# A change to a kernel

A Trainium2 kernel in Tile. Each change is traced through the code before it is run; then its result is given, and at the end why.

## The inputs

From the reference program:

~~~python
kernel_name = 'mk_recurrent_d1_jaxref_r8_f6554f'
_drawn_inputs = setup_inputs
def setup_inputs(seed: int=0):
    np.random.seed(seed)
    _w = jnp.asarray
    def _L0_attn_setup():
        import jax, jax.numpy as jnp
        import numpy as np
        B, L, D = (2, 256, 256)
        H, G, E = (16, 4, 128)
        KV = H // G
        OUT = D
        key = jax.random.key(seed)
        ks = jax.random.split(key, 12)
        s_in = 1.0 / np.sqrt(D)
        s_o = 1.0 / np.sqrt(H * E)
        return {'x': jax.random.normal(ks[0], (B, L, D), jnp.float32), 'Wq': jax.random.normal(ks[1], (D, H * E), jnp.float32) * s_in, 'bq': jnp.zeros((H * E,), jnp.float32), 'Wk': jax.random.normal(ks[2], (D, KV * E), jnp.float32) * s_in, 'bk': jnp.zeros((KV * E,), jnp.float32), 'Wv': jax.random.normal(ks[3], (D, KV * E), jnp.float32) * s_in, 'bv': jnp.zeros((KV * E,), jnp.float32), 'Wo': jax.random.normal(ks[4], (H * E, OUT), jnp.float32) * s_o, 'bo': jnp.zeros((OUT,), jnp.float32), 'gamma': jnp.ones((OUT,), jnp.float32), 'beta': jnp.zeros((OUT,), jnp.float32)}
    _L0_attn_in = _L0_attn_setup()
    def _L0_ffn_setup():
        import jax, jax.numpy as jnp
        import numpy as np
        HIDDEN = 256
        INTER = 1024
        BATCH, LOCAL_SEQ = (2, 512)
        key = jax.random.key(seed)
        k1, k2, k3 = jax.random.split(key, 3)
        h_shard = jax.random.normal(k1, (BATCH, LOCAL_SEQ, HIDDEN), dtype=jnp.float32)
        w_gate_up = jax.random.normal(k2, (2 * INTER, HIDDEN), dtype=jnp.float32) * 0.02
        w_down = jax.random.normal(k3, (HIDDEN, INTER), dtype=jnp.float32) * 0.02
        return {'h_shard': h_shard, 'w_gate_up': w_gate_up, 'w_down': w_down}
    _L0_ffn_in = _L0_ffn_setup()
    _d = {'L0_attn_x': _L0_attn_in['x'], 'L0_attn_Wq': _L0_attn_in['Wq'], 'L0_attn_bq': _L0_attn_in['bq'], 'L0_attn_Wk': _L0_attn_in['Wk'], 'L0_attn_bk': _L0_attn_in['bk'], 'L0_attn_Wv': _L0_attn_in['Wv'], 'L0_attn_bv': _L0_attn_in['bv'], 'L0_attn_Wo': _L0_attn_in['Wo'], 'L0_attn_bo': _L0_attn_in['bo'], 'L0_attn_gamma': _L0_attn_in['gamma'], 'L0_attn_beta': _L0_attn_in['beta'], 'L0_ffn_w_gate_up': _L0_ffn_in['w_gate_up'], 'L0_ffn_w_down': _L0_ffn_in['w_down']}
    _x0 = _d['L0_attn_x']
    _d['L0_attn_x'] = jax.random.normal(jax.random.fold_in(jax.random.key(seed), 1), (4, 512, 256), dtype=_x0.dtype)
    del _x0
    return _d
def setup_inputs(seed=0):
    import zlib
    import numpy as np
    out = dict(_drawn_inputs(seed))
    spreads = {'L0_attn_bq': (0.0, 0.8),
     'L0_attn_bk': (0.0, 0.8),
     'L0_attn_bv': (0.0, 0.8),
     'L0_attn_bo': (0.0, 0.8),
     'L0_attn_gamma': (1.0, 0.6),
     'L0_attn_beta': (0.0, 0.8)}
    factors = {'L0_attn_Wq': 8.0,
     'L0_attn_Wk': 8.0,
     'L0_attn_Wv': 8.0,
     'L0_attn_Wo': 8.0,
     'L0_ffn_w_gate_up': 2.798}
    for name, (base, spread) in spreads.items():
        noise = np.random.default_rng([zlib.crc32(name.encode()), seed]).standard_normal(out[name].shape)
        drawn = base * np.exp(spread * noise) if base else spread * noise
        out[name] = jnp.asarray(drawn.astype(out[name].dtype))
    for name, factor in factors.items():
        out[name] = (out[name] * factor).astype(out[name].dtype)
    return out
~~~

## The kernel

This version passes the check below. Lines that stand in the diff are not repeated here, as marked.

~~~python
import math
from contextlib import ExitStack, contextmanager, nullcontext
import concourse.bass as bass
import concourse.tile as tile
from concourse import mybir
from concourse.bass import ds, ts
from concourse.masks import make_identity
from concourse._compat import with_exitstack
F32 = mybir.dt.float32
F32R = mybir.dt.float32r
AF = mybir.ActivationFunctionType
ALU = mybir.AluOpType
PSUM = bass.MemoryType.PSUM
DRAM = bass.MemoryType.DRAM
P = 128
# ... lines 16 to 24 stand in the diff
    tc: tile.TileContext,
    x: bass.AP,
    wq: bass.AP,
    bqT: bass.AP,
    wk: bass.AP,
    bkT: bass.AP,
    wv: bass.AP,
    bvT: bass.AP,
    wo: bass.AP,
    bo: bass.AP,
    gamma: bass.AP,
    beta: bass.AP,
    wguT: bass.AP,
    wdT: bass.AP,
    out: bass.AP,
):
    nc = tc.nc
    B, L, D = x.shape
    E = bqT.shape[0]
    H = bqT.shape[1]
    KV = bkT.shape[1]
    G = H // KV
    INTER = wdT.shape[0]
    NT = L // P
    ND = D // P
    NI = INTER // P
    assert E == P and L == 512 and KV * E == 512 and G == 4 and ND == 2
    SCALE = 1.0 / math.sqrt(E)
    const = ctx.enter_context(tc.tile_pool(name="const", bufs=1))
    work = ctx.enter_context(tc.tile_pool(name="work", bufs=2))
    psum = ctx.enter_context(tc.tile_pool(name="psum", bufs=2, space=PSUM))
    dram = ctx.enter_context(tc.tile_pool(name="dram", bufs=1, space=DRAM))
    latest = {}
    @contextmanager
    def behind(*keys):
        with ExitStack() as stack:
            for k in keys:
                for ins in latest[k]:
                    stack.enter_context(tc.issue_after(ins.ins))
            yield
    def pair(tag, bufs, name, n=512):
        return work.tile([P, 2, n], F32R, tag=tag, bufs=bufs, name=name)
    def split_psum(dst, src, bias=None):
        hi, lo = dst[:, 0], dst[:, 1]
        if bias is None:
            first = nc.scalar.copy(hi, src)
            second = nc.vector.tensor_tensor(lo, src, hi.bitcast(F32), ALU.subtract)
        else:
            first = nc.scalar.activation(hi, src, AF.Identity, bias=bias)
            second = nc.vector.scalar_tensor_tensor(lo, src, bias, hi.bitcast(F32), ALU.add, ALU.subtract)
        return first, second
    def product(out_ap, lhs, rhs, first, last, **kw):
        nc.tensor.matmul(out_ap, lhs[0], rhs[0], start=first, stop=False, **kw)
        nc.tensor.matmul(out_ap, lhs[0], rhs[1], start=False, stop=False, **kw)
        nc.tensor.matmul(out_ap, lhs[1], rhs[0], start=False, stop=last, **kw)
    mhalf = const.tile([P, NT], F32, name="mhalf")
    nc.gpsimd.memset(mhalf, -0.5)
    warm = const.tile([P, 1], F32, name="warm")
    nc.scalar.activation(warm, mhalf[:, 0:1], AF.Silu)
    def split_sbuf(dst, src, hi_on, lo_on):
        if hi_on is nc.scalar:
            nc.scalar.copy(dst[0], src)
        else:
            hi_on.tensor_scalar(dst[0], src, 1.0, 1.0, ALU.mult, ALU.mult)
        lo_on.tensor_tensor(dst[1], src, dst[0].bitcast(F32), ALU.subtract)
    def load_w(name, views, hi_on=None, lo_on=None):
        st = work.tile([P, 1024], F32, tag="stage", bufs=2, name=f"st_{name}")
        at = 0
        for v in views:
            n = math.prod(v.shape[1:])
            dst = st[:, ds(at, n)]
            if len(v.shape) == 3:
# ... lines 97 to 119 stand in the diff
    gu_v = wguT.rearrange("(c p) (u f) -> c p u f", p=P, u=2)
    wd_v = wdT.rearrange("(f p) n -> p f n", p=P)
    wq_v = wq.rearrange("(c p) (r g e) -> c g p r e", p=P, r=G, g=KV)
    wo_v = wo.rearrange("(r g e) n -> g e r n", r=G, g=KV)
    xs = {0: load_x(0)}
    st_first = work.tile([P, ND, 2, 2, P], F32, tag="stage", bufs=2, name="st_gu0")
    def load_first(f):
        for c in range(ND):
            nc.sync.dma_start(st_first[:, c, :, f], gu_v[c][:, :, ts(f, P)])
    for t in range(0, NT, 2):
# ... lines 130 to 136 stand in the diff
            split_sbuf((v[:, 0, c, :, f], v[:, 1, c, :, f]), st_first[:, c, :, f], nc.scalar, lo_on or nc.gpsimd)
    ident = const.tile([P, P], F32, name="ident")
    make_identity(nc, ident)
    warm_up = psum.tile([P, P], F32, tag="y0", bufs=1, name="warm_up")
    for _ in range(16):
        nc.tensor.transpose(warm_up, ident, ident)
    mv = const.tile([P, B, NT, 2], F32, name="mv")
    rstd = const.tile([P, B, NT], F32, name="rstd")
    def moments(dst, src, name):
        st = work.tile([P, nc.vector.BN_STATS_DIM], F32, tag="st", bufs=4, name=name)
        nc.vector.bn_stats(st, src)
        nc.vector.bn_aggr(dst, st)
    def inverse_root(dst, var):
        nc.vector.tensor_scalar(dst, var, EPS, 1.0, ALU.add, ALU.mult)
        nc.gpsimd.tensor_tensor(dst, dst, mhalf[:, : dst.shape[1]], ALU.pow)
    def stats(b, t0, t1):
        for t in range(t0, t1):
            moments(mv[:, b, t], xs[b][:, t], f"st_{b}_{t}")
        inverse_root(rstd[:, b, t0:t1], mv[:, b, t0:t1, 1])
    xT_dram = [dram.tile([P, ND, 2, L], F32, tag=f"xT{b}", name=f"xT_dram_{b}") for b in range(B)]
    fin_dram = [dram.tile([P, NT, 3, D], F32, tag=f"fin{b}", name=f"fin_dram_{b}") for b in range(B)]
    w_dram = {(k, g): dram.tile([P, 2, 1024], F32, tag=f"w{k}{g}", name=f"w_dram_{k}{g}") for k in "qo" for g in range(KV)}
    def normed(b, t):
        xn = work.tile([P, D], F32, tag="xn", bufs=2, name=f"xn_{b}_{t}")
        nc.vector.tensor_scalar(
            xn, xs[b][:, t], mv[:, b, t, 0:1], rstd[:, b, t : t + 1], ALU.subtract, ALU.mult
        )
        nc.sync.dma_start(fin_dram[b][:, t, 0], xn)
        return xn
# ... lines 166 to 174 stand in the diff
        for c in range(ND):
            dst = xT[b][c][:, :, ds(t * P, 2 * P)]
            latest["xT"] = split_psum(dst, pt[:, c].rearrange("p k q -> p (k q)"))
        if t + 2 == NT:
            for c in range(ND):
                nc.sync.dma_start(xT_dram[b][:, c], xT[b][c].bitcast(F32))
    def reload(b):
        xT[b] = [pair("xT", 2, f"xT_{b}_{c}_again") for c in range(ND)]
        for c in range(ND):
            nc.sync.dma_start(xT[b][c].bitcast(F32), xT_dram[b][:, c])
    def x_pair(b, c):
        return xT[b][c][:, 0], xT[b][c][:, 1]
    stats(0, 0, 1)
    stats(0, 1, 2)
    stats(0, 2, 3)
    stats(0, 3, 4)
    transposed(0, 0)
    split_first(0)
    transposed(0, 2)
    split_first(1)
    wgu = [w_first]
    mask = const.tile([P, L], F32, name="mask")
    nc.gpsimd.memset(mask, 0.0)
    for r in range(G):
        nc.gpsimd.affine_select(
            out=mask[ts(r, S), ds(L - S, S)],
            in_=mask[ts(r, S), ds(L - S, S)],
            compare_op=ALU.is_ge,
            fill=MASK / SCALE,
            base=0,
            pattern=[[-1, S]],
            channel_multiplier=1,
        )
    for s in range(1, 4):
        with behind("xT"):
            wgu.append(
                load_w(
                    f"gu{s}",
                    [gu_v[c][:, :, ts(s, 256)] for c in range(ND)],
                    nc.scalar,
                    nc.gpsimd if s == 2 else nc.vector,
                )
            )
    for b in range(1, B):
        xs[b] = load_x(b)
    wd = [load_w(f"d{s}", [wd_v[:, ts(s, 4)]]) for s in range(2)]
    bq_sb = const.tile([P, H], F32, name="bq_sb")
    bk_sb = const.tile([P, KV], F32, name="bk_sb")
    bv_sb = const.tile([P, KV], F32, name="bv_sb")
    bo_sb = const.tile([P, D], F32, name="bo_sb")
    gb_sb = work.tile([P, 2, D], F32, tag="q0", bufs=2, name="gb_sb")
    gamma_sb, beta_sb = gb_sb[:, 0], gb_sb[:, 1]
    nc.sync.dma_start(gamma_sb, gamma.partition_broadcast(P))
    nc.sync.dma_start(beta_sb, beta.partition_broadcast(P))
    nc.sync.dma_start(bk_sb, bkT)
# ... lines 230 to 245 stand in the diff
    def gate_up(b, f):
        nonlocal n_ff, places
# ... lines 248 to 257 stand in the diff
            for u in range(2):
                for c in range(ND):
                    at = c * 512 + u * 256 + (f % 2) * P
                    hi, lo = x_pair(b, c)
                    product(
                        ps[u][:, ts(m, n)],
                        (w[:, 0, ds(at, P)], w[:, 1, ds(at, P)]),
                        (hi[:, ts(m, n)], lo[:, ts(m, n)]),
                        m == 0 and c == 0,
# ... lines 267 to 273 stand in the diff
            places = h_tiles(b)
        hT = next(places)
        nc.scalar.copy(hT[:, 0], h)
        nc.vector.tensor_tensor(hT[:, 1], h, hT[:, 0].bitcast(F32), ALU.subtract)
        inner[b, f] = hT
    def down(b, t):
        pd = psum.tile([P, D], F32, tag=f"y{t % 2}", bufs=1, name=f"pd_{b}_{t}")
        for f in range(NI):
            hT = inner[b, f][:, :, ts(t, P)]
            w = wd[f // 4][:, :, ts(f % 4, D)]
            product(pd, (hT[:, 0], hT[:, 1]), (w[:, 0], w[:, 1]), f == 0, f == NI - 1)
        g = work.tile([P, 3, D], F32, tag="gate", bufs=2, name=f"gate_{b}_{t}")
        latest.setdefault("gate", []).append(nc.scalar.activation(g[:, 0], pd, AF.Silu))
        eng = nc.gpsimd if b + 1 < B else nc.vector
        eng.tensor_tensor(g[:, 1], g[:, 0], gamma_sb, ALU.mult)
# ... lines 289 to 305 stand in the diff
        k = pair("k", 3, f"kT_{b}_{g}")
        split_psum(k, pk, bk_sb[:, g : g + 1])
        kT[b, g] = k
# ... lines 309 to 315 stand in the diff
                pv,
                (xp[0][:, ts(t, P)], xp[1][:, ts(t, P)]),
                (wv_sb[:, 0, ts(c, 512)], wv_sb[:, 1, ts(c, 512)]),
# ... lines 319 to 355 stand in the diff
        if i == 0:
# ... lines 357 to 363 stand in the diff
                (k[:, 0, :seen], k[:, 1, :seen]),
                True,
                True,
            )
        pr = p[:, t, :seen]
        nc.vector.tensor_tensor_reduce(
            pr,
            ps[:, :seen],
            mask[:, L - seen :],
            scale=-SCALE,
            scalar=HIGHEST,
            op0=ALU.add,
            op1=ALU.min,
            accum_out=least[:, r : r + 1],
        )
        with behind("gate") if (b, g, i) == (0, 0, 0) else nullcontext():
            exp = nc.scalar.activation(
                pr,
                pr,
                AF.Exp,
                bias=least[:, r : r + 1],
                scale=-1.0,
                accum_out=total[:, r : r + 1],
            )
# ... lines 388 to 395 stand in the diff
                normalized(b, g, i, k)
    def normalized(b, g, i, t):
# ... lines 398 to 447 stand in the diff
        first = g == 0 and r == 0 and i < 2
        if first:
            acc[b, i] = psum.tile([P, 2, D], F32, tag=f"y{i}", bufs=1, name=f"py_{b}_{i}")
        py = acc[b, i % 2][:, i // 2]
        c = ctxT[b, g, i]
        product(
            py,
            (c[:, 0, ts(r, P)], c[:, 1, ts(r, P)]),
            (wos[b * KV + g][:, 0, ts(r, D)], wos[b * KV + g][:, 1, ts(r, D)]),
            first,
            g == KV - 1 and r == G - 1,
            skip_group_check=True,
        )
        if g == KV - 1 and r == G - 1:
            if b not in ys:
                ys[b] = work.tile([P, NT, D], F32, tag="stage", bufs=2, name=f"y_{b}")
            nc.vector.tensor_tensor(ys[b][:, i], py, bo_sb, ALU.add)
    def activated(b, tiles):
        t0, t1 = min(tiles), max(tiles) + 1
        nc.scalar.activation(ys[b][:, t0:t1], ys[b][:, t0:t1], AF.Gelu)
    fin = {}
    def load_fin(b, t, tag="gate"):
        fin[b, t] = work.tile([P, 3, D], F32, tag=tag, bufs=2, name=f"fin_{b}_{t}")
        nc.sync.dma_start(fin[b, t], fin_dram[b][:, t])
    def finished(b, t, last):
        y = ys[b][:, t]
        f = fin.pop((b, t))
        (nc.vector if last else nc.gpsimd).tensor_tensor(y, y, f[:, 0], ALU.add)
        moments(mv2[:, b, t], y, f"st2_{b}_{t}")
        rs = work.tile([P, 1], F32, tag="rs2", name=f"rs2_{b}_{t}")
        inverse_root(rs, mv2[:, b, t, 1:2])
        nc.vector.scalar_tensor_tensor(y, y, mv2[:, b, t, 0:1], f[:, 1], ALU.subtract, ALU.mult)
        nc.vector.scalar_tensor_tensor(y, y, rs, f[:, 2], ALU.mult, ALU.add)
        nc.sync.dma_start(out[b].rearrange("(t p) d -> t p d", p=P)[t], y)
    for b in range(1, B):
        with behind("xT"):
            stats(b, 0, NT)
    wk_sb = load_w("k", [wk.rearrange("(c p) n -> p c n", p=P)])
    wv_sb = load_w("v", [wv.rearrange("(c p) n -> p c n", p=P)])
    def load_group(kind, ph):
        b, g = divmod(ph, KV)
        to = wqs if kind == "q" else wos
        if b == 0:
            views = [wq_v[c, g] for c in range(ND)] if kind == "q" else [wo_v[g]]
# ... lines 492 to 508 stand in the diff
            if b > 0 and f < NT:
                down(b - 1, f)
            if b + 1 < B:
                if f in (3, 5):
                    transposed(b + 1, f - 3)
                if b + 2 == B and f == NI - 1:
# ... lines 515 to 560 stand in the diff
    def finished_behind(b, t):
# ... lines 562 to 635 stand in the diff
    L0_attn_bq,
    L0_attn_Wk,
    L0_attn_bk,
    L0_attn_Wv,
    L0_attn_bv,
    L0_attn_Wo,
    L0_attn_bo,
    L0_attn_gamma,
    L0_attn_beta,
    L0_ffn_w_gate_up,
    L0_ffn_w_down,
):
    import numpy as _np
    import concourse.bacc as _bacc
    from concourse.bass_utils import run_bass_kernel_spmd as _run
    given = {
        "x": L0_attn_x,
        "wq": L0_attn_Wq,
        "bqT": _np.asarray(L0_attn_bq).reshape(-1, P).T,
        "wk": L0_attn_Wk,
        "bkT": _np.asarray(L0_attn_bk).reshape(-1, P).T,
        "wv": L0_attn_Wv,
        "bvT": _np.asarray(L0_attn_bv).reshape(-1, P).T,
        "wo": L0_attn_Wo,
        "bo": L0_attn_bo,
        "gamma": L0_attn_gamma,
        "beta": L0_attn_beta,
        "wguT": _np.asarray(L0_ffn_w_gate_up).T,
        "wdT": _np.asarray(L0_ffn_w_down).T,
    }
    nc = _bacc.Bacc("TRN2", target_bir_lowering=False, num_devices=1, dynamic_dma_scratch_size=1024)
    arrays, args = {}, []
    for name, a in given.items():
        a = _np.ascontiguousarray(a)
        arrays[f"in_{name}_dram"] = a
        args.append(
            nc.dram_tensor(f"in_{name}_dram", a.shape, mybir.dt.from_np(a.dtype), kind="ExternalInput").ap()
        )
    shape = arrays["in_x_dram"].shape
    args.append(nc.dram_tensor("out_0_dram", shape, F32, kind="ExternalOutput").ap())
    with tile.TileContext(nc, schedule_with_timeline_sim=True) as tc:
        kernel_body(tc, *args)
    r = _run(nc, [arrays], core_ids=[0])
    return r.results[0]["out_0_dram"]
~~~

## The check

Each version is built for the chip and then run in the instruction-level simulator with its race detector on. The run must end, and the outputs must be finite and agree with the reference within bounds. A version can fail by a data race, a semaphore race, a deadlock, NaN or inf, wrong values, a read of memory that it has not written, or a refusal by the build. The simulator fills memory that was never written with NaN and refuses most reads of bytes that still belong to an earlier tile. Tile gives a tile its slot at its first write; tiles of one tag take their slots in the order in which the code first writes them, while other ready work may be reordered; a deadlock over slots is found when the kernel is built.

## Change 1, to the kernel above

~~~diff
--- before.py
+++ after.py
@@ -16,9 +16,8 @@
 EPS = 1e-5
 S = 32
 MASK = -1e9
-AHEAD = 3
+ON_DVE = ((1, 1), (3, 2), (3, 3))
 HIGHEST = 3.4028235e38
-TUNE = {'a0': 0.119, 'a1': 0.3, 's0': 0.673, 's1': 0.335, 't0': 0.293, 't1': 0.231, 'w0': 0.519, 'w1': 0.5, 'o0': -0.076, 'o1': 0.537, 'gelu_at': (0, 1), 'gelu_pos': 0.0, 'fin_g': 1, 'fin_pos': 0.616, 'gelu_behind': 'ctx', 'qd': (1, 2, 1, 0), 'l0': 0.295, 'l1': 0.095, 'l2': 0.234, 'end': {'tab': -1.229, 'T1': 0.136, 'W1': 0.362, 'T0': 0.1, 'W0': 1.019, 'Ob': 0.072, 'Obs': 0.05, 'O1': 0.6, 'O1s': 0, 'O0': 1.0199999999999998, 'key': 'ctx', 'keyb': 'pT', 'G3': 0.1, 'F3': 0.101, 'Gb': 0.5, 'Fb': 0.65, 'vec': True}}
 @with_exitstack
 def kernel_body(
     ctx: ExitStack,
@@ -97,23 +96,22 @@
                 dst = dst.rearrange("p (a n) -> p a n", a=v.shape[1])
             nc.sync.dma_start(dst, v)
             at += n
-        w = work.tile([P, 2, 1024], F32R, tag="w", bufs=10, name=f"w_{name}")
+        w = work.tile([P, 2, 1024], F32R, tag="w", bufs=12, name=f"w_{name}")
         n = 512
         for k in range(1024 // n):
             split_sbuf(
                 (w[:, 0, ts(k, n)], w[:, 1, ts(k, n)]), st[:, ts(k, n)], hi_on or nc.gpsimd, lo_on or nc.gpsimd
             )
         return w
-    p_tiles = [const.tile([P, NT, L], F32, name=f"p{k}") for k in range(2)]
-    p_first = [const.tile([P, NT, P], F32, name=f"pf{k}") for k in range(2)]
-    def clear(p, n):
+    p_tiles = [const.tile([P, NT, (i + 1) * P], F32, name=f"p{i}") for i in range(NT)]
+    def clear(i):
         for t in range(NT - 1):
-            nc.gpsimd.memset(p[:, t, ds(n - P + (t + 1) * S, P - (t + 1) * S)], 0.0)
+            nc.gpsimd.memset(p_tiles[i][:, t, ds(i * P + (t + 1) * S, P - (t + 1) * S)], 0.0)
     def load_x(b):
         if b < 2:
             t = work.tile([P, NT, D], F32, tag="xT", bufs=2, name=f"x_{b}")
         else:
-            t = p_tiles[0][:, ts(b - 2, 2)].rearrange("p a n -> p (a n)").rearrange("p (t d) -> p t d", d=D)
+            t = p_tiles[NT - 1][:, ts(b - 2, 2)].rearrange("p a n -> p (a n)").rearrange("p (t d) -> p t d", d=D)
         if b > 0:
             nc.sync.dma_start(t, x[b].rearrange("(t p) d -> p t d", p=P))
         return t
@@ -130,7 +128,7 @@
         for k in range(2):
             nc.sync.dma_start(xs[0][:, t + k], x[0, ts(t + k, P)])
         load_first(t // 2)
-    w_first = work.tile([P, 2, 1024], F32R, tag="w", bufs=10, name="w_gu0")
+    w_first = work.tile([P, 2, 1024], F32R, tag="w", bufs=12, name="w_gu0")
     def split_first(f, lo_on=None):
         v = w_first.rearrange("p s (c u f n) -> p s c u f n", c=ND, u=2, f=2)
         for c in range(ND):
@@ -166,9 +164,9 @@
     xT = {}
     def transposed(b, t):
         if t == 0:
-            xT[b] = [pair("pt", 4, f"xT_{b}_{c}") for c in range(ND)]
+            xT[b] = [pair("pt", 5, f"xT_{b}_{c}") for c in range(ND)]
         xn = [normed(b, t), normed(b, t + 1)]
-        pt = psum.tile([P, ND, 2, P], F32, tag="t", bufs=2, name=f"pxt_{b}_{t}")
+        pt = psum.tile([P, ND, 2, P], F32, tag="s", bufs=2, name=f"pxt_{b}_{t}")
         for c in range(ND):
             for k in range(2):
                 nc.tensor.transpose(pt[:, c, k], xn[k][:, ts(c, P)], ident)
@@ -230,16 +228,29 @@
     nc.sync.dma_start(bq_sb, bqT)
     nc.sync.dma_start(bv_sb, bvT)
     nc.sync.dma_start(bo_sb, bo.partition_broadcast(P))
-    ff_tags = [("s", 2), ("s", 2), ("t", 2), ("t", 2), ("mm", 1), ("c", 1)]
+    banks = psum.tile([P, G, 2, 2 * P], F32, tag="c", bufs=1, name="banks")
     def h_tiles(b):
-        if b % 2 == 0 or b + 1 == B:
-            for k in range(2 if b % 2 == 0 else 1):
-                t = work.tile([P, G, 2, L], F32R, tag="q", bufs=2, name=f"hq_{b}_{k}")
-                yield from (t[:, r] for r in range(G))
+        def in_q():
+            t = work.tile([P, 3, 2, L], F32R, tag="q", bufs=2, name=f"hq_{b}")
+            yield from (t[:, k] for k in range(3))
+        def in_k(n):
+            yield from (pair("k", 3, f"hk_{b}_{k}") for k in range(n))
+        def in_w(n):
+            for m in range(n):
+                t = work.tile([P, 2, 2, L], F32R, tag="w", bufs=12, name=f"hw_{b}_{m}")
+                yield from (t[:, k] for k in range(2))
+        if b == 0:
+            yield from in_q()
+            yield from in_k(2)
+            yield from in_q()
+        elif b % 2:
+            yield from in_w(2) if b + 1 < B else in_q()
+            yield from in_q() if b + 1 < B else in_k(1)
+            yield from in_k(1) if b + 1 < B else in_w(2)
         else:
-            yield from (pair("k", 3, f"hk_{b}_{k}") for k in range(3))
-        if b % 2:
-            yield from (pair("v", 5, f"hv_{b}_{k}") for k in range(5))
+            yield from in_q()
+            yield from in_k(1)
+            yield from in_w(2)
     n_ff = 0
     places = None
     inner = {}
@@ -248,10 +259,12 @@
         ps = []
         w = wgu[f // 2]
         for u in range(2):
-            tags = ff_tags if b + 1 < B else ff_tags[:4]
-            tag, bufs = tags[n_ff % len(tags)]
+            k = n_ff % (G + 2 if b + 1 < B else G)
             n_ff += 1
-            ps.append(psum.tile([P, L], F32, tag=tag, bufs=bufs, name=f"pg_{b}_{f}_{u}"))
+            if k < G:
+                ps.append(banks[:, k].rearrange("p a n -> p (a n)"))
+            else:
+                ps.append(psum.tile([P, L], F32, tag="s", bufs=2, name=f"pg_{b}_{f}_{u}"))
         parts = 2 if (b, f) == (0, 0) else 1
         n = L // parts
         for m in range(parts):
@@ -267,7 +280,7 @@
                         c == ND - 1,
                         skip_group_check=parts > 1,
                     )
-        h = work.tile([P, L], F32, tag="ctx", bufs=2, name=f"h_{b}_{f}")
+        h = work.tile([P, L], F32, tag="ctx", bufs=3, name=f"h_{b}_{f}")
         nc.scalar.activation(h, ps[0], AF.Silu)
         nc.vector.tensor_tensor(h, h, ps[1], ALU.mult)
         if f == 0:
@@ -289,17 +302,14 @@
         eng.tensor_tensor(g[:, 2], g[:, 0], beta_sb, ALU.mult)
         eng.tensor_tensor(g[:, 2], g[:, 2], xs[b][:, t], ALU.add)
         nc.sync.dma_start(fin_dram[b][:, t, 1:], g[:, 1:])
-    kT, vv, qT, probs, pT, ctxT = {}, {}, {}, {}, {}, {}
+    kT, qT, probs, pT, ctxT = {}, {}, {}, {}, {}
     wqs, wos = {}, {}
-    q0, k0 = {}, {}
-    banks = ["mm", "c"]
-    def free_bank():
-        banks.append(banks.pop(0))
-        return banks[-1]
+    q0, k0, vr = {}, {}, {}
+    v_dram = [dram.tile([KV, L, 2, E], F32, tag=f"v{b}", name=f"v_dram_{b}") for b in range(B)]
     def whole(dst, t):
         nc.gpsimd.tensor_tensor(dst, t[:, 0].bitcast(F32), t[:, 1].bitcast(F32), ALU.add)
     def keys(b, g):
-        pk = psum.tile([P, L], F32, tag=free_bank(), bufs=1, name=f"pk_{b}_{g}")
+        pk = psum.tile([P, L], F32, tag="s", bufs=2, name=f"pk_{b}_{g}")
         for c in range(ND):
             at = c * 512 + g * E
             product(pk, (wk_sb[:, 0, ds(at, E)], wk_sb[:, 1, ds(at, E)]), x_pair(b, c), c == 0, c == ND - 1)
@@ -309,7 +319,7 @@
         k0[b, g] = work.tile([P, P], F32, tag="k0", bufs=2, name=f"k0_{b}_{g}")
         whole(k0[b, g], k[:, :, :P])
     def values(b, t):
-        pv = psum.tile([P, KV * E], F32, tag=free_bank(), bufs=1, name=f"pv_{b}_{t}")
+        pv = psum.tile([P, KV * E], F32, tag="s", bufs=2, name=f"pv_{b}_{t}")
         for c in range(ND):
             xp = x_pair(b, c)
             product(
@@ -319,37 +329,40 @@
                 c == 0,
                 c == ND - 1,
             )
-        v = pair("v", 5, f"v_{b}_{t}")
+        v = pair("pt", 5, f"v_{b}_{t}")
         split_psum(v, pv)
-        vv[b, t] = v
+        nc.sync.dma_start(
+            v_dram[b][:, ts(t, P)].rearrange("g p s e -> p s g e"),
+            v.bitcast(F32).rearrange("p s (g e) -> p s g e", g=KV),
+        )
+    def values_beside(b, g, h):
+        n = L // S // 2
+        vr[b, g, h] = work.tile([P, n, 2, E], F32R, tag="w", bufs=12, name=f"vr_{b}_{g}_{h}")
+        for r in range(G):
+            nc.sync.dma_start(
+                vr[b, g, h][ts(r, S)].rearrange("p c s e -> p c (s e)").bitcast(F32),
+                v_dram[b][g, ts(h, L // 2)].rearrange("(c k) s e -> k c (s e)", k=S),
+            )
     def queries(b, g, r):
         h = r * KV + g
-        pq = psum.tile([P, L], F32, tag=free_bank(), bufs=1, name=f"pq_{b}_{h}")
+        pq = psum.tile([P, L], F32, tag="s", bufs=2, name=f"pq_{b}_{h}")
         w = wqs[b * KV + g]
         for c in range(ND):
             at = c * 512 + r * E
             product(pq, (w[:, 0, ds(at, E)], w[:, 1, ds(at, E)]), x_pair(b, c), c == 0, c == ND - 1)
         if r == 0:
-            qT[b, g] = work.tile([P, 2, L // S, G, S], F32R, tag="q", bufs=2, name=f"qT_{b}_{g}")
+            qT[b, g] = work.tile([P, 2, L // S - NT, G, S], F32R, tag="q", bufs=2, name=f"qT_{b}_{g}")
             q0[b, g] = work.tile([P, NT, G, S], F32, tag="q0", bufs=2, name=f"q0_{b}_{g}")
-        q = qT[b, g][:, :, :, r]
-        split_psum(q, pq.rearrange("p (t n) -> p t n", n=S), bq_sb[:, h : h + 1])
-        whole(q0[b, g][:, :, r], q[:, :, :NT])
+        pq = pq.rearrange("p (t n) -> p t n", n=S)
+        nc.scalar.activation(q0[b, g][:, :, r], pq[:, :NT], AF.Identity, bias=bq_sb[:, h : h + 1])
+        split_psum(qT[b, g][:, :, :, r], pq[:, NT:], bq_sb[:, h : h + 1])
     def scores(b, g, i, t):
-        n = (i + 1) * P
         seen = i * P + (t + 1) * S
         k = kT[b, g]
         if t == 0:
-            if (b, g, i) in steps[-3:]:
-                p = work.tile([P, NT, n], F32, tag="w", bufs=10, name=f"p_{b}_{g}_{i}")
-                clear(p, n)
-            elif i == 0:
-                p = p_first[(b * KV + g) % 2]
-            else:
-                p = p_tiles[steps.index((b, g, i)) % 2][:, :, L - n :]
-            least = work.tile([P, NT], F32, tag="least", bufs=3, name=f"least_{b}_{g}_{i}")
-            total = work.tile([P, NT], F32, tag="total", bufs=3, name=f"total_{b}_{g}_{i}")
-            probs[b, g, i] = p, least, total
+            least = work.tile([P, NT], F32, tag="least", bufs=4, name=f"least_{b}_{g}_{i}")
+            total = work.tile([P, NT], F32, tag="total", bufs=4, name=f"total_{b}_{g}_{i}")
+            probs[b, g, i] = p_tiles[i], least, total
         p, least, total = probs[b, g, i]
         r = t
         ps = psum.tile([P, L], F32, tag="s", bufs=2, name=f"ps_{b}_{g}_{i}_{t}")
@@ -357,7 +370,7 @@
             q = q0[b, g][:, t].rearrange("p r n -> p (r n)")
             nc.tensor.matmul(ps[:, :seen], q, k0[b, g][:, :seen], start=True, stop=True)
         else:
-            q = qT[b, g][:, :, i * NT + t].rearrange("p s r n -> p s (r n)")
+            q = qT[b, g][:, :, (i - 1) * NT + t].rearrange("p s r n -> p s (r n)")
             product(
                 ps[:, :seen],
                 (q[:, 0], q[:, 1]),
@@ -388,8 +401,6 @@
         if r == 0:
             latest["exp"] = []
         latest["exp"].append(exp)
-        if (b, g) == (B - 1, KV - 1):
-            latest[f"exp{i}"] = latest["exp"]
         if t == G - 1:
             latest["dve"] = [nc.vector.reciprocal(total, total)]
             for k in range(NT):
@@ -398,50 +409,47 @@
         p, _, total = probs[b, g, i]
         pr = p[:, t, : i * P + (t + 1) * S]
         latest["pool"] = [nc.gpsimd.tensor_scalar(pr, pr, total[:, t : t + 1], 1.0, ALU.mult, ALU.mult)]
-        if moved(b, g, i):
-            if t == 0:
-                turned[b, g, i] = work.tile([P, NT, i + 1, NT, S], F32, tag="w", bufs=10, name=f"pu_{b}_{g}_{i}")
-            u = turned[b, g, i]
-            nc.vector.transpose(u[:, :, :, t], p[:, t].rearrange("p (j c k) -> p c j k", c=NT, k=S))
-    def moved(b, g, i):
-        return i > 0 and (b, g, i) not in steps[-3:]
-    def exchanged(b, g, i):
-        u = turned.pop((b, g, i)).rearrange("p c j t n -> p (c j t n)")
-        n = (i + 1) * P
-        d = dram.tile([G, S, NT, n], F32, tag="pd", bufs=3, name=f"pd_{b}_{g}_{i}")
-        nc.sync.dma_start(d.rearrange("r k c n -> (r k) (c n)"), u)
-        w = work.tile([P, G, n], F32, tag="w", bufs=10, name=f"pw_{b}_{g}_{i}")
-        for c in range(NT):
-            nc.sync.dma_start(w[ts(c, S)], d[:, :, c].rearrange("r k n -> k r n"))
-        placed[b, g, i] = w
     def transposed_probs(b, g, i, j):
-        if moved(b, g, i):
-            src = placed[b, g, i][:, :, ts(j, P)]
-            t = pair("pt", 4, f"pT_{b}_{g}_{i}_{j}")
-            hi, lo = (t[:, k].rearrange("p (r n) -> p r n", r=G) for k in range(2))
-            nc.scalar.copy(hi, src)
-            (nc.gpsimd if j % 2 else nc.vector).tensor_tensor(lo, src, hi.bitcast(F32), ALU.subtract)
-            pT[b, g, i, j] = t
-            return
         p = probs[b, g, i][0]
-        pt = psum.tile([P, G, NT, S], F32, tag="t", bufs=2, name=f"pt_{b}_{g}_{i}_{j}")
-        for t in range(NT):
-            nc.tensor.transpose(pt[:, :, t], p[:, t, ts(j, P)], ident)
-        t = pair("pt", 4, f"pT_{b}_{g}_{i}_{j}")
-        latest["pT"] = split_psum(t, pt.rearrange("p r t n -> p (r t n)"))[:1]
-        pT[b, g, i, j] = t
-    def weighted(b, g, i, j):
-        if j == 0:
-            tag = "mm" if (b, g, i) == steps[-1] else "c"
-            ctxT[b, g, i] = psum.tile([P, G * P], F32, tag=tag, bufs=1, name=f"pc_{b}_{g}_{i}")
-        pc = ctxT[b, g, i]
-        t = pT.pop((b, g, i, j))
-        v = vv[b, j][:, :, ts(g, E)]
-        product(pc, (v[:, 0], v[:, 1]), (t[:, 0], t[:, 1]), j == 0, j == i)
-        if j == i:
-            c = pair("stage" if (b, g, i) == steps[-1] else "ctx", 2, f"ctxT_{b}_{g}_{i}")
-            latest["ctx"] = split_psum(c, pc, bv_sb[:, g : g + 1])[:1]
-            ctxT[b, g, i] = c
+        u = work.tile([P, NT, NT, S], F32, tag="u", bufs=3, name=f"pu_{b}_{g}_{i}_{j}")
+        nc.vector.transpose(u, p[:, :, ts(j, P)].rearrange("p t (c k) -> p c t k", k=S))
+        u = u.rearrange("p c t q -> p c (t q)")
+        h = i // 2
+        both = j < 2 * h + 1
+        if (b, g, h, j) not in pT:
+            if both:
+                t = work.tile([P, 2, NT, 2, P], F32R, tag="w", bufs=12, name=f"pT_{b}_{g}_{h}_{j}")
+            else:
+                t = pair("pt", 5, f"pT_{b}_{g}_{h}_{j}").rearrange("p s (c i n) -> p s c i n", c=NT, i=1)
+            pT[b, g, h, j] = t
+        t = pT[b, g, h, j][:, :, :, i % 2 if both else 0]
+        nc.scalar.copy(t[:, 0], u)
+        lo_on = nc.vector if (i, j) in ON_DVE else nc.gpsimd
+        lo_on.tensor_tensor(t[:, 1], u, t[:, 0].bitcast(F32), ALU.subtract)
+    def weighted(b, g, h):
+        for j in range(2 * h + 2):
+            t = pT.pop((b, g, h, j))
+            v = vr[b, g, j // 2]
+            first = 0 if j < 2 * h + 1 else 1
+            for c in range(NT):
+                for a, d in ((0, 0), (0, 1), (1, 0)):
+                    for r in range(G):
+                        nc.tensor.matmul(
+                            banks[:, r, h, first * P :],
+                            v[ts(r, S), (j % 2) * NT + c, a],
+                            t[ts(r, S), d, c].rearrange("p i n -> p (i n)"),
+                            start=j == 0 and c == 0 and a == d,
+                            stop=c == NT - 1 and a == 1 and j >= 2 * h,
+                            skip_group_check=True,
+                            tile_position=(r * S, 0),
+                        )
+        for m in range(2):
+            c = pair("ctx", 3, f"ctxT_{b}_{g}_{h}_{m}")
+            hi, lo = (c[:, k].rearrange("p (r n) -> p r n", r=G) for k in range(2))
+            src, bias = banks[:, :, h, ts(m, P)], bv_sb[:, g : g + 1]
+            latest["ctx"] = [nc.scalar.activation(hi, src, AF.Identity, bias=bias)]
+            nc.vector.scalar_tensor_tensor(lo, src, bias, hi.bitcast(F32), ALU.add, ALU.subtract)
+            ctxT[b, g, 2 * h + m] = c
     acc, ys = {}, {}
     mv2 = const.tile([P, B, NT, 2], F32, name="mv2")
     def projected(b, g, i, r):
@@ -492,17 +500,12 @@
             to[ph] = load_w(f"{kind}{g}", views)
             nc.sync.dma_start(w_dram[kind, g], to[ph].bitcast(F32))
         else:
-            to[ph] = work.tile([P, 2, 1024], F32R, tag="w", bufs=10, name=f"w_{kind}_{b}_{g}")
+            to[ph] = work.tile([P, 2, 1024], F32R, tag="w", bufs=12, name=f"w_{kind}_{b}_{g}")
             nc.sync.dma_start(to[ph].bitcast(F32), w_dram[kind, g])
     load_group("q", 0)
     load_group("o", 0)
-    steps = []
-    for b in range(B):
-        for g in range(KV):
-            order = range(NT)
-            if (b, g) == (B - 1, KV - 1):
-                order = reversed(order)
-            steps += [(b, g, i) for i in order]
+    steps = [(b, g, h) for b in range(B) for g in range(KV) for h in range(2)]
+    steps[-2:] = reversed(steps[-2:])
     for b in range(B):
         for f in range(NI):
             gate_up(b, f)
@@ -515,46 +518,31 @@
                     reload(0)
             elif f == 1:
                 keys(0, 0)
-            elif f < 2:
-                pass
-            elif f < 6:
-                queries(0, 0, f - 2)
-            elif f == 6:
+            elif f == 2:
                 values(0, 0)
-            else:
-                keys(0, 1)
-    placed, turned = {}, {}
+            elif f == 3:
+                values(0, 1)
+            elif f > 3:
+                queries(0, 0, f - NT)
     for t in range(NT):
         down(B - 1, t)
-    for p in p_tiles:
-        clear(p, L)
-    for p in p_first:
-        clear(p, P)
+        if t < 2:
+            values(0, t + 2)
+        elif t == 2:
+            keys(0, 1)
+    for i in range(NT):
+        clear(i)
+    for h in range(2):
+        values_beside(0, 0, h)
     load_group("q", 1)
-    for r in range(G):
-        scores(0, 0, 0, r)
-    values(0, 1)
-    banks = ["mm"]
-    for i in range(1, AHEAD):
-        for r in range(G):
-            scores(0, 0, i, r)
-            if i == AHEAD - 1 and r % 2:
-                queries(0, 1, r // 2)
-        exchanged(0, 0, i)
-    def ahead(b, g, n):
-        if g == 0 and n + 1 < NT and (b, n) != (0, 0):
-            yield values, (b, n + 1)
-        ph = b * KV + g
-        if n == NT - 1:
-            if ph + 2 < B * KV:
-                yield keys, divmod(ph + 2, KV)
-                for r in range(2):
-                    yield queries, (*divmod(ph + 2, KV), r)
-        if n == 0 and ph + 1 < B * KV:
-            for r in range(2, G):
-                yield queries, (*divmod(ph + 1, KV), r)
-        if g == KV - 1 and b + 1 < B and n == NT - 1:
-            yield values, (b + 1, 0)
+    def tiles_of(h):
+        return (2 * h, 2 * h + 1)
+    for i in tiles_of(0):
+        for t in range(NT):
+            scores(0, 0, i, t)
+    transposed_all = {s: [(i, j) for i in tiles_of(s[2]) for j in range(i + 1)] for s in steps}
+    for i, j in transposed_all[steps[0]]:
+        transposed_probs(0, 0, i, j)
     def load_group_behind(kind, ph):
         with behind("pool") if ph < KV else nullcontext():
             load_group(kind, ph)
@@ -562,74 +550,69 @@
         with behind("pool", "dve"):
             finished(b, t, False)
     def activated_behind(b, tiles):
-        with behind(TUNE.get("gelu_behind", "ctx")):
+        with behind("ctx"):
             activated(b, tiles)
-    for s, (b, g, i) in enumerate(steps[:-2]):
-        n = s % NT
+    NPH = B * KV
+    for s, (b, g, h) in enumerate(steps):
+        n = s % 2
+        ph = b * KV + g
         chunks = []
-        for m, (f, a) in enumerate(ahead(b, g, n)):
-            pos = TUNE.get("a0", 0.01) + TUNE.get("a1", 0.3) * m
-            chunks.append((pos, f, a))
-        if s + AHEAD < len(steps):
-            step = steps[s + AHEAD]
+        if n == 0 and ph + 1 < NPH:
             for r in range(G):
-                chunks.append((TUNE["s0"] + TUNE["s1"] * r, scores, step + (r,)))
-            if moved(*step):
-                chunks.append((1.9, exchanged, step))
-        for j in range(i + 1):
-            chunks.append((TUNE.get("t0", 0.2) + TUNE.get("t1", 0.4) * j / (i + 1), transposed_probs, (b, g, i, j)))
-            chunks.append((TUNE.get("w0", 0.45) + TUNE.get("w1", 0.5) * j / (i + 1), weighted, (b, g, i, j)))
+                chunks.append((0.05 + 0.15 * r, queries, (*divmod(ph + 1, KV), r)))
+        if n == 1 and ph + 2 < NPH:
+            chunks.append((0.45, keys, divmod(ph + 2, KV)))
+        if g == KV - 1 and b + 1 < B:
+            for m in range(2):
+                chunks.append((0.15 + 0.3 * m, values, (b + 1, 2 * n + m)))
+        if s + 1 < len(steps):
+            nb, ng, nh = steps[s + 1]
+            for m, i in enumerate(tiles_of(nh)):
+                for t in range(NT):
+                    chunks.append((0.0 + 0.3 * m + 0.075 * t, scores, (nb, ng, i, t)))
+            for m, (i, j) in enumerate(transposed_all[steps[s + 1]]):
+                chunks.append((0.65 + 0.35 * m / len(transposed_all[steps[s + 1]]), transposed_probs, (nb, ng, i, j)))
+        chunks.append((0.7, weighted, (b, g, h)))
+        if n == 1 and ph + 1 < NPH:
+            for m in range(2):
+                chunks.append((0.71, values_beside, (*divmod(ph + 1, KV), m)))
         if s > 0:
-            for r in range(G):
-                chunks.append((TUNE.get("o0", 0.1) + TUNE.get("o1", 0.12) * r, projected, steps[s - 1] + (r,)))
+            pb, pg, phh = steps[s - 1]
+            for m, i in enumerate(tiles_of(phh)):
+                for r in range(G):
+                    chunks.append((0.08 + 0.3 * m + 0.075 * r, projected, (pb, pg, i, r)))
         if b > 0:
-            if (g, n) == TUNE.get("gelu_at", (0, NT - 1)):
-                chunks.append((TUNE.get("gelu_pos", 0.0), activated_behind, (b - 1, range(NT))))
+            if g == 0 and n == 1:
+                chunks.append((0.0, activated_behind, (b - 1, range(NT))))
                 chunks.append((0.2, load_fin, (b - 1, 0)))
-            elif g == TUNE.get("fin_g", 1):
-                if n + 1 < NT:
-                    chunks.append((0.2, load_fin, (b - 1, n + 1)))
-                chunks.append((TUNE.get("fin_pos", 0.7), finished_behind, (b - 1, n)))
-        ph = b * KV + g
-        if n == 1 and ph + 1 < B * KV:
+                chunks.append((0.2, load_fin, (b - 1, 1)))
+            elif g == 1:
+                for m in range(2):
+                    chunks.append((0.6 + 0.2 * m, finished_behind, (b - 1, 2 * n + m)))
+                    if n == 0:
+                        chunks.append((0.9, load_fin, (b - 1, 2 + m)))
+        if n == 0 and ph + 1 < NPH:
             chunks.append((0.9, load_group_behind, ("o", ph + 1)))
-        if n == 0 and ph + 2 < B * KV:
+        if n == 0 and ph + 2 < NPH:
             chunks.append((0.9, load_group_behind, ("q", ph + 2)))
-        if n == 1 and g == KV - 2 and b + 1 < B:
+        if n == 0 and g == KV - 2 and b + 1 < B:
             chunks.append((0.9, reload, (b + 1,)))
+        if s + 1 == len(steps):
+            for m in range(2):
+                chunks.append((0.75, load_fin, (B - 1, 2 + m)))
         for _, f, a in sorted(chunks, key=lambda c: c[0]):
             f(*a)
-    third, before, s1, s0 = steps[-4:]
-    for m, st in enumerate((third, before, s1, s0)):
-        load_fin(B - 1, st[2], ("gate", "xT")[m // 2])
-    def table():
-        with behind(*(f"exp{i}" for i in range(NT))):
-            nc.scalar.activation(warm, mhalf[:, 0:1], AF.Gelu)
-    def activated_last(t, key):
-        with behind(key):
-            activated(B - 1, [t])
-    E_ = TUNE.get("end", {})
-    chunks = [(E_.get("tab", -1.0), table, ())]
-    for j in range(s1[2] + 1):
-        chunks.append((E_.get("T1", 0.0), transposed_probs, s1 + (j,)))
-        chunks.append((E_.get("W1", 0.3), weighted, s1 + (j,)))
-    for j in range(s0[2] + 1):
-        chunks.append((E_.get("T0", 0.1), transposed_probs, s0 + (j,)))
-        chunks.append((E_.get("W0", 0.4), weighted, s0 + (j,)))
-    for r in range(G):
-        chunks.append((E_.get("Ob", 0.2) + E_.get("Obs", 0.05) * r, projected, before + (r,)))
-        chunks.append((E_.get("O1", 0.6) + E_.get("O1s", 0.0) * r, projected, s1 + (r,)))
-        chunks.append((E_.get("O0", 0.7), projected, s0 + (r,)))
-    key = E_.get("key", "exp0")
-    chunks.append((E_.get("G3", 0.15), activated_last, (third[2], key)))
-    chunks.append((E_.get("F3", 0.16), finished, (B - 1, third[2], False)))
-    chunks.append((E_.get("Gb", 0.5), activated_last, (before[2], E_.get("keyb", "exp0"))))
-    chunks.append((E_.get("Fb", 0.65), finished, (B - 1, before[2], False)))
-    for _, f, a in sorted(chunks, key=lambda c: c[0]):
-        f(*a)
-    for _, _, t in (s1, s0):
+    nc.scalar.activation(warm, mhalf[:, 0:1], AF.Gelu)
+    activated(B - 1, [2, 3])
+    for t in (2, 3):
+        finished(B - 1, t, False)
+    for t in (0, 1):
+        load_fin(B - 1, t)
+        for r in range(G):
+            projected(B - 1, KV - 1, t, r)
+    for t in (0, 1):
         activated(B - 1, [t])
-        finished(B - 1, t, E_.get("vec", True) or t == s0[2])
+        finished(B - 1, t, True)
 def kernel(
     L0_attn_x,
     L0_attn_Wq,
~~~

### Trace

1. The hunks, in order.
   - Constants: `AHEAD` and `TUNE` go, `ON_DVE` arrives.
   - SBUF tags: `w` goes from 10 to 12 slots, `pt` from 4 to 5, `ctx` from 2 to 3. `v` is removed, `u` (3) is new, and the `q` tile shrinks. The probability tiles become `p_tiles[0..3]`, and `least`/`total` get 4 slots.
   - PSUM: `t` and `mm` go. `banks` is one tile `[P,4,2,256]` under `c`, and `keys`, `values` and `queries` use `s`.
   - FFN places: `h_tiles` is rewritten over `q`, `k`, `w`.
   - Values: these go through `v_dram` and return replicated on four row groups in `vr`. Queries keep 12 groups in `qT` and 4 in `q0`.
   - Probabilities: DVE 32x32 transposes feed `pT`. `weighted` uses row tiles `(r*S,0)`.
   - Schedule: `steps` are halves (b,g,h) with the last two reversed, and the end is rewritten.

2. PSUM room. `banks` has 2048 fp32, 8192 B, four banks. `s` has 2, `y0` and `y1` one each, which totals 8. `pxt` holds 512 fp32, one bank. The room is exactly full and fits.

3. Do two row tiles write one bank? `banks[:, r, h, first * P :]` lies in bank r, because `[2,256]` fp32 is 2 KiB. Row tile r owns bank r alone. The Trainium skill's PSUM page says different row tiles may not share a bank, and here they do not.

4. Accumulation bits. For h=0, j=0, c=0, the pair (0,0) starts with width 256. (0,1) and (1,0) do not start. j=1 has `first`=1 and adds to columns 128:256, whose bits j=0 set. For h=1, the start clears the bits of the finished h=0 columns and leaves their data. j=0,1,2 have width 256 and j=3 width 128. Every query tile i gets keys j up to i.

5. Layout. `scores` puts row r*32+q, slot t, key k in `p`. The transpose gives `u[r*32+k, c, t, q]`, key j*128+c*32+k. `vr` row r*32+k, index `(j % 2) * NT + c`, half j//2 holds the same key. The output column is t*32+q, and the copy into `c` uses (r n), which `projected` reads with `ts(r, P)`. Shapes for j=3 are `[P,2,4,1,128]`. These agree.

6. Causal zeros. `clear(i)` zeroes from i*128+(t+1)*32 to (i+1)*128 for t=0..2, and `scores` writes only `:seen`. The zeros survive reuse. `x_2` and `x_3` live in `p_tiles[3]` until the last `down`, and `clear` comes after in code, so the tracked overlap orders it.

7. Queries. `qT` index `(i - 1) * NT + t` runs 0..11 for i=1..3, and `pq[:, NT:]` has 12 groups. `q0` takes the first four. i=0 reads `q0` and `k0`.

8. FFN slots. Four tiles of b are needed before `down(b-1,3)`.
   - b=0 takes q(3), k(2), q(3).
   - b=1 starts in two `w` slots beyond the ten weights.
   - b=2 starts with q(3) and k(1), released by b=0.
   - b=3 starts in the other q and a free k. `keys(0,0)` at f=1 holds the third k.
   - `keys(0,1)` comes after `hk_2` is free.
   No cycle appears.

9. Attention slots in `w`. Step (ph,0) begins with wk, wv, one wq, two wo, two vr, one pT, which is 8. Three more pT make at most 11. Step (ph,1) begins with 10 and takes one, and `weighted` then frees 3 and the old vr before `values_beside` takes 2. Twelve suffice. `ctx` frees two by 0.605, and 0.7 takes two. `gate` alternates two loads and two finishes. At the end `load_fin` for 0 and 1 comes after both finishes.

10. Values before use. `values(b+1, 0..3)` come at 0.15 and 0.45 of both halves of g=3, and `values_beside` at 0.71 of the second. `reload(b+1)` at g=2, n=0, 0.9 precedes `keys` at n=1. The first phase has all four before its replication. The DRAM write and read are tracked by Tile.

11. PSUM collision in the new evacuation. ACT m=1 and DVE m=0 read the same four banks. Both go through the one tile `banks`, and Tile serialises any same-bank pair of two engines within a tensor.

12. SBUF room, in bytes per partition, each tile rounded to 32. Const tiles:
    - p_tiles 4*(128+256+384+512)*4 = 20480
    - ident 512, mask 2048, bo 1024
    - mv 128, mv2 128, rstd 64, bq 64
    - mhalf, warm, bk, bv 32 each, 128
    Sum 24576.

13. Work tiles:
    - w 12*8192 = 98304; stage 8192; xT 8192
    - pt 5*4096 = 20480; q 2*12288 = 24576; k 12288
    - ctx 3*4096 = 12288; u 3*2048 = 6144; q0 4096
    - gate 6144; xn 2048; k0 1024
    - st 128, least 128, total 128, rs2 64
    Sum 204224. With const the total is 228800.

14. The limit. The Trainium skill's SBUF page gives 224 KiB active, 229376 B, less the DMA descriptor scratch, normally 16 KiB. The kernel sets `dynamic_dma_scratch_size=1024`, which leaves 228352. 228800 exceeds it by 448. Without rounding, const is 24500 and the small work tags 232, so the total is 228508, still 156 over.

15. Does the same count agree with the passing code? w -16384, pt -4096, ctx -4096, u -6144, q +8192, v +20480, least and total -64 give 226688, which is 1664 under 228352. The count is consistent with the old version building. The change adds 2112, more than that room. The tags all overlap in one pool held for the whole kernel, so nothing is reclaimed.

16. Weighing. Data flow, slots, bits and banks close. The one place that does not close is the space sum, which passes the limit by a few hundred bytes. It is doubtful only if the 1024 B scratch is not charged to each partition, in which case 576 B would remain. If it is charged, the refusal comes at build, before any run. The forecast is a refusal for space, with low confidence.

Verdict before the run: the build refuses it (chance of passing: 48 in 100).

### Result

The version was refused by the build.

~~~text
ValueError: Not enough space for pool "work" with 199.4375 kb per partition, max_allocated=0 in MemoryType.SB. There was 198.84375 kb per partition left
  Pool allocated at kernel.py:53
  line 660, in kernel: kernel_body(tc, *args)
~~~

## Trying a fix

Steps 13 to 15 found it: 199.4375 kb is step 13's 204224 B for "work". The 198.84375 kb left is 203616 B, 160 under what step 14 leaves after const, so the overrun is 608 B. The new tag "u" can give one 2048 B slot.

~~~diff
--- before.py
+++ after.py
@@ -412,5 +412,5 @@
     def transposed_probs(b, g, i, j):
         p = probs[b, g, i][0]
-        u = work.tile([P, NT, NT, S], F32, tag="u", bufs=3, name=f"pu_{b}_{g}_{i}_{j}")
+        u = work.tile([P, NT, NT, S], F32, tag="u", bufs=2, name=f"pu_{b}_{g}_{i}_{j}")
         nc.vector.transpose(u, p[:, :, ts(j, P)].rearrange("p t (c k) -> p c t k", k=S))
         u = u.rearrange("p c t q -> p c (t q)")
~~~

Pool "work" falls to 202176 B, 1440 under the 203616 left. Each `u` is written by one transpose and last read by the subtraction of the same `transposed_probs` call, so two slots cannot close a cycle; a third call only waits for one of the two before it. No value or layout changes. The remaining risk is a fault that the refusal hid, in the row-tiled matmuls or the slot order of the rewritten schedule, neither of which has yet run. Chance of passing: 77 in 100.

The patched version passed the check.

The run confirms that the shortage was the only fault the check met; the patched version was not run on a chip. The patch cures it: the tag `u` really takes 2048 B less. It gives up the third `u` slot, so a third `transposed_probs` call waits for the readers of one of the two before it, and keeps the rest of the change. Giving up another raised slot instead, such as the fifth of `pt`, was not tried.

## Why change 1 failed

The tags of one pool are all held while the pool is open, here for the whole kernel, so each costs its `bufs` times its padded largest tile, and the sum must fit what `const` and the scratch leave. The slot rule comes from Tile, the active 224 KiB from the Trainium skill's SBUF page. Before the change `work` was 202112 B, 1504 B under the space left; the net growth of 2112 B exceeded that.

On a chip. The build refuses this version, so no program exists and nothing reaches a chip.

The trace in hindsight. The forecast was right. Steps 12 to 15 decided it, and step 13's total for `work` is exact. Step 14 says "228800 exceeds it by 448"; the true overrun is 608 B. The 160 B missing lie outside `work`, in the `const` sum of step 12 or in the assumed limit of 228352 B; the printed lines do not say which. Step 15's "1664 under 228352" is 1504 B against the space really left, while its growth of 2112 B is exact. The refusal settles the doubt in step 16 over whether "576 B would remain", and the one in step 14 over rounding. The patched version passed, so the slots, banks, bits and layout that steps 2 to 11 argue for raised no fault in the check.

To carry over. When a change raises `bufs`, enlarges a tile or adds a tag, add up every tag of the pools open at once in that memory in bytes, with small tiles padded and each tag sized to its largest tile, and compare the net growth with the room the passing version had.
